# A change to a kernel

A Trainium2 kernel in raw Bass. Each change is traced through the code before it is run; then its result is given, and at the end why.

## The inputs

From the reference program:

~~~python
kernel_name = 'mk_conv_attn_hybrid_d4_conv_nchw512_r4_17e2eb'
~~~

The reference program's inputs, by name, type and shape:

~~~text
x: float32 [2, 128, 32, 32]
L0_conv_bn1_g: float32 [128]
L0_conv_bn1_b: float32 [128]
L0_conv_bn2_g: float32 [128]
L0_conv_bn2_b: float32 [128]
L0_conv_qw: float32 [8, 16, 16]
L0_conv_kw: float32 [8, 16, 16]
L0_conv_vw: float32 [8, 16, 16]
L0_conv_out_w: float32 [128, 128]
L0_conv_out_b: float32 [128]
L0_conv_off_dw_w: float32 [16, 1, 6, 6]
L0_conv_off_dw_b: float32 [16]
L0_conv_off_pw_w: float32 [2, 16]
L0_conv_cpb_w1: float32 [2, 32]
L0_conv_cpb_b1: float32 [32]
L0_conv_cpb_w2: float32 [32, 32]
L0_conv_cpb_b2: float32 [32]
L0_conv_cpb_w3: float32 [32, 1]
L0_conv_cpb_b3: float32 [1]
L0_conv_mlp_w1: float32 [512, 128]
L0_conv_mlp_b1: float32 [512]
L0_conv_mlp_w2: float32 [128, 512]
L0_conv_mlp_b2: float32 [128]
L1_conv_gn_w: float32 [128]
L1_conv_gn_b: float32 [128]
L1_conv_wq: float32 [128, 128]
L1_conv_bq: float32 [128]
L1_conv_wk: float32 [128, 128]
L1_conv_bk: float32 [128]
L1_conv_wv: float32 [128, 128]
L1_conv_bv: float32 [128]
L1_conv_wo: float32 [128, 128]
L1_conv_bo: float32 [128]
L2_attn_W_qkv: float32 [128, 384]
L2_attn_rel_table: float32 [257, 16]
L2_attn_W_out: float32 [128, 128]
L2_attn_b_out: float32 [128]
L2_ffn_W1: float32 [512, 128]
L2_ffn_b1: float32 [512]
L2_ffn_W2: float32 [512, 512]
L2_ffn_b2: float32 [512]
L2_ffn_W3: float32 [128, 512]
L2_ffn_b3: float32 [128]
L3_attn_Wq: float32 [64, 128]
L3_attn_Wk: float32 [64, 128]
L3_attn_Wv: float32 [128, 128]
L3_attn_Wg: float32 [128, 128]
L3_attn_Wgk1: float32 [16, 128]
L3_attn_Wgk2: float32 [64, 16]
L3_attn_bgk2: float32 [64]
L3_attn_g_norm_w: float32 [32]
L3_attn_Wo: float32 [128, 128]
L3_ffn_expert_sel: float32 [32, 128]
L3_ffn_keys: float32 [32, 128, 32]
L3_ffn_values: float32 [32, 32, 128]
~~~

## The kernel

This version passes the check below. Parts that the changes do not touch are left out, as marked.

~~~python
from contextlib import ExitStack
import numpy as np
import concourse.bass as bass
from concourse import mybir
F32 = mybir.dt.float32
I32 = mybir.dt.int32
ALU = mybir.AluOpType
ACT = mybir.ActivationFunctionType
AX = mybir.AxisListType
P = 128
NB = 2
PIX = 1024
T = NB * PIX
# ... lines 14 to 16 left out
class Stage:
# ... lines 18 to 22 left out
    def sb(self, name, shape, dt=F32):
        return self.ctx.enter_context(self.nc.sbuf_tensor(name, shape, dt))
    def sem(self, name):
        if name not in self.sems:
            self.sems[name] = self.nc.alloc_semaphore("%s_%d" % (name, self.number))
        return self.sems[name]
    def block(self):
        block = self.ctx.enter_context(self.nc.Block())
# ... lines 31 to 45 left out
        self.eng, self.sem, self.n = eng, sem, 0
# ... lines 47 to 50 left out
def bc(ap, axis, n):
    shape = list(ap.shape)
    ap = ap.unsqueeze(axis)
    shape.insert(axis, n)
    return ap.broadcast_to(shape)
# ... lines 56 to 67 left out
class Weights:
    def __init__(self, tile, at):
        self.tile, self.at = tile, at
    def __getitem__(self, name):
        c, rows, n = self.at[name]
        return self.tile[0:rows, c:c + n]
HEADS = 8
DH = 16
HW = 32
HK = 8
KEYS = HK * HK
# ... lines 79 to 81 left out
PAIRS = HEADS // 2
BATCHES = 8
HALF = PIX // 2
# ... lines 85 to 91 left out
def l0_pack(w):
# ... lines 93 to 122 left out
    p.add("cpb_b2", np.tile(L("cpb_b2"), 4).reshape(P, 1))
    p.add("cpb_b3", np.tile(L("cpb_b3"), P).reshape(P, 1))
    rows = np.arange(P)
# ... lines 126 to 135 left out
    p.add("minus_x", -(rows % HW + 0.5).astype(np.float32).reshape(P, 1))
    p.add("minus_y", np.stack([-(4 * c + rows // HW + 0.5) for c in range(8)], axis=1).astype(np.float32))
    return p
def mlp_pack(w):
# ... lines 140 to 142 left out
        p.add(n, L(n).reshape(P, 1))
    p.add("mlp_w1", L("mlp_w1").T)
# ... lines 145 to 158 stand in the diff
        negb2 = st.sb("sc_negb2", [P, 1])
        block = st.block()
# ... lines 161 to 167 stand in the diff
    H1R = WORK[:, RING + 6 * 2 * HALF:RING + 12 * 2 * HALF].rearrange("p (s u q) -> p s u q", s=3, q=HALF)
    return B, H1R
def image(v):
    return v.rearrange("p u (y x) -> p u y x", x=HW)
def place(c):
    return c // 8, c // 4 % 2, c % 4
def rows_sum(pool, A, B, H1R, c):
# ... lines 175 to 180 stand in the diff
    for j in range(4):
        for u in range(4):
            ins = pe.matmul(PS[32 * u:32 * u + 32, j], second_layer(W, j),
# ... lines 184 to 190 stand in the diff
    s1 = sb("l0_s1", [P, 1])
    part = lambda at, n: SPARE[:, at:at + n]
    XN = part(0, T)
    XT = part(2048, NB * 8 * P).rearrange("p (c k) -> p c k", k=P)
    TAP = part(4096, PE_TAPS * P).rearrange("p (t o) -> p t o", o=P)
    ACCS = part(8192, 2 * P).rearrange("p (k y b x) -> p k y b x", k=2, b=NB, y=HK)
    qpad = part(9472, 4 * 10 * NB * PADW).rearrange("p (f y b x) -> p f y b x", f=4, b=NB, x=PADW)
    ones = sb("l0_ones", [P, P])
# ... lines 199 to 215 stand in the diff
    CONV, ZED, GRID_X, GRID_Y, KVB, IDLE = 4, 5, 6, 4, 6, 7
    XT_BANK = (6, 7, 0, 1)
    KCOL = NB * P
# ... lines 219 to 222 left out
    @block.gpsimd
    def _(pool):
# ... lines 225 to 240 stand in the diff
        dve.memset(busy, 1.0).then_inc(sem("busy"), 1)
        dve.wait_ge(first, 16)
        link(dve.tensor_scalar(s1[:], W["bn1_g"], BN_SCALE, None, ALU.mult))
        for b in range(NB):
            dve.wait_ge(x_in[b], 16)
            c = slice(b * PIX, (b + 1) * PIX)
            dve.tensor_scalar(XN[:, c], X[:, c], s1[:, 0:1], W["bn1_b"], ALU.mult, ALU.add).then_inc(sem("xn"), 1)
        dve.tensor_tensor(TAP, bc(W["ident"], 1, PE_TAPS), bc(W["off_dw_w"][:, 0:PE_TAPS], 2, P), ALU.mult
# ... lines 249 to 260 left out
        for name in ("conv_even", "conv_odd"):
            dve.wait_ge(sem(name), (TAPS - PE_TAPS) // 2)
        dve.tensor_tensor(ACCS[:, 0], ACCS[:, 0], ACCS[:, 1], ALU.add).then_inc(sem("conv_dve"), 1)
        dve.wait_ge(rest, 16)
        dve.tensor_scalar(negb2[:], W["cpb_b2"], -1.0, None, ALU.mult).then_inc(sem("negb2"), 1)
        dve.wait_ge(sem("tanh"), 1)
        link(dve.scalar_tensor_tensor(V[:], V[:], 4.0, W["kgrid"], ALU.mult, ALU.add))
# ... lines 268 to 320 stand in the diff
            act.dma_start(X[:, b * PIX:(b + 1) * PIX], x_dram[b].rearrange("c h w -> c (h w)")).then_inc(x_in[b], 16)
        act.wait_ge(sem("border"), 1)
        for n in range(NCH):
            act.wait_ge(sem("q"), n + 1)
            act.activation(inner(n), PS[:, n].rearrange("p (y f x) -> p y f x", f=4, x=HW),
                           ACT.Copy).then_inc(sem("q_in"), 1)
        for n in range(NCH):
            act.activation(Q[:, n * CH:(n + 1) * CH], PS[:, n], ACT.Copy).then_inc(sem("q_flat"), 1)
        for n in range(2):
            act.wait_ge(sem("xt"), n + 1)
            act.activation(turned(n), PS[:, XT_BANK[n]], ACT.Copy).then_inc(sem("xt_act"), 1)
        act.wait_ge(sem("conv"), 1)
        act.activation(off[:].rearrange("p b (y x) -> p y b x", x=HK),
                       PS[:, CONV, 0:NB * KEYS].rearrange("p (y b x) -> p y b x", b=NB, x=HK), ACT.Gelu,
                       bias=W["off_dw_b"]).then_inc(sem("off"), 1)
        act.wait_ge(sem("shift"), 1)
# ... lines 337 to 389 stand in the diff
                                   W["ident"])
            ins.then_inc(sem("xt"), 1)
        pe.wait_ge(sem("busy"), 1)
        for _ in range(5):
            keep_clock(busy[:, 0:P], busy)
# ... lines 395 to 398 left out
        turn(1)
        pe.wait_ge(sem("taps"), 1)
# ... lines 401 to 406 stand in the diff
        pe.wait_ge(rest, 16)
        pe.wait_ge(sem("off"), 1)
        for c in range(2):
            for b in range(NB):
                r = 32 * (NB * c + b)
                ins = pe.matmul(PS[r:r + 32, ZED, 0:KEYS], W["off_pw"][:, 32 * c:32 * c + 32], off[:, b], start=True,
                                stop=True, tile_position=(0, r), skip_group_check=True)
        ins.then_inc(sem("shift"), 1)
        pe.wait_ge(sem("q_flat"), NCH)
        turn(2)
        turn(3)
        pe.wait_ge(sem("xt_act"), 2)
        pe.wait_ge(sem("tanh"), 1)
        pe.wait_ge(sem("ones"), 1)
        pe.wait_ge(sem("spread"), 1)
        for c in range(2):
            for b in range(NB):
                r = 32 * (NB * c + b)
                ins = pe.matmul(PS[:, (GRID_Y if c else GRID_X) + b], ones[r:r + 32],
# ... lines 426 to 432 stand in the diff
                pe.wait_ge(sem("xt_dve"), 2)
            else:
                pe.wait_ge(sem("a"), g)
                pe.wait_ge(sem("b"), g)
            for c in range(2):
                for b in range(NB):
                    r = 32 * (NB * c + b)
                    f = F[r:r + 32]
                    if c:
                        f = f.rearrange("p (i r x) -> p r i x", i=2, r=2)
                    ins = pe.matmul(PS[:, NB * c + b], W["cpb_w1"][r:r + 32, g * P:(g + 1) * P], f, start=True, stop=True,
# ... lines 444 to 484 stand in the diff
    B, H1R = position_rows(WORK)
    at = lambda k, n: WORK[:, RING + k * 2 * HALF:RING + (k + n) * 2 * HALF]
    H2R = at(0, 3).rearrange("p (s j q) -> p s j q", s=3, q=HALF)
    H2M = at(3, 3).rearrange("p (s j q) -> p s j q", s=3, q=HALF)
    H1M = at(12, 4).rearrange("p (s u q) -> p s u q", s=2, q=HALF)
    RELU, MAX, ACC, NEGB = 4, 0, 6, 7
    rows = lambda half: slice(16 * half, 16 * half + 16)
    last_group = lambda n: 2 * (n % PAIRS) + 2
    @block.gpsimd
    def _(pool):
        for c in range(1, CYCLES):
            n, half, i = place(c)
            if c >= 3:
                pool.wait_ge(sem("x2_relu"), c - 2)
            if c % 8 == 0:
                pool.wait_ge(sem("a"), last_group(n))
                pool.wait_ge(sem("b"), last_group(n))
            if c == 2:
                pool.wait_ge(sem("sampled"), 8)
            rows_sum(pool, A, B, H1R, c).then_inc(sem("added"), 1)
    @block.scalar
    def _(act):
        def relu1(c, part):
            if c >= CYCLES:
                return
            act.wait_ge(sem("added"), c + 1)
            h = H1R[:, (c + 1) % 3, 2 * part:2 * part + 2]
            act.activation(h, h, ACT.Relu).then_inc(sem("relu"), 1)
        def relu2(c, part):
            act.wait_ge(sem("x2_relu" if part else "x1_relu"), c + 1)
            if c >= 2 - part:
# ... lines 516 to 524 stand in the diff
            relu2(c, 1)
            relu1(c + 2, 1)
    @block.vector
    def _(dve):
# ... lines 529 to 543 stand in the diff
            if c >= 2 - part:
                dve.wait_ge(sem("l3_max"), c - 1 + part)
            j = 0 if part else 2
            dve.tensor_tensor(image(H2M[:, (2 * c + part) % 3]), image(PS[:, MAX + j:MAX + j + 2]),
                              bc(NEGC[:, j:j + 2, n, i, rows(half)], 3, HW), ALU.max).then_inc(sem("h2_max"), 1)
        def tile_out(h):
            dve.wait_ge(sem("l3_max"), 4 * (h + 1))
            n, half = divmod(h, 2)
            d = bc(D[:, n, rows(half)], 2, HW)
# ... lines 553 to 561 stand in the diff
                dve.wait_ge(sem("d"), 1)
                dve.tensor_copy(D[:].rearrange("p n y -> p (n y)"), PS[:, ACC, 0:NB * PAIRS * HW]).then_inc(sem("d_out"), 1)
                dve.wait_ge(sem("d_out"), 1)
            max1(c + 1)
# ... lines 566 to 570 left out
    def _(pe):
# ... lines 572 to 580 stand in the diff
                                    W["cpb_w3"][:, (2 * i + 1) * HID:(2 * i + 2) * HID], NEGC[:, j, :, i],
                                    start=(i == 0), stop=(i == 3), tile_position=(0, 32 * j), skip_group_check=True)
            ins.then_inc(sem("d"), 1)
        def negb(n):
            b, q = divmod(n, PAIRS)
            if n:
                pe.wait_ge(sem("h1_max"), 8 * n)
            r = 32 * (NB + b)
            for low in range(2):
                k = 2 * q + low
                ins = pe.matmul(PS[:, NEGB, low * 256:low * 256 + 256], W["cpb_w1"][r:r + 32, k * P:(k + 1) * P],
                                F[r:r + 32].rearrange("p (i r x) -> p i r x", i=2, r=2)[:, :, 1], start=True,
                                stop=True, tile_position=(r, 0), skip_group_check=True)
            ins.then_inc(sem("negb"), 1)
        def layer2(j, bank, h):
            for u in range(4):
                ins = pe.matmul(PS[32 * u:32 * u + 32, bank], w2(j), h[32 * j:32 * j + 32, u], start=True, stop=True,
                                tile_position=(32 * j, 32 * u))
            return ins
        def layer2_relu(c, part):
            if part == 0:
                pe.wait_ge(sem("relu"), 2 * (c + 1))
# ... lines 603 to 605 left out
            layer2(2 * part + 1, RELU + 1, H1R[:, (c + 1) % 3]).then_inc(sem("x2_relu" if part else "x1_relu"), 1)
        def layer2_max(c, part):
            if part == 0:
                pe.wait_ge(sem("h1_max"), c + 1)
# ... lines 610 to 614 left out
        def query_keys(h):
            n, half = divmod(h, 2)
# ... lines 617 to 621 left out
            pe.matmul(PS[:, ACC], KM[:, b, 2 * q:2 * q + 2].rearrange("p g k -> p (g k)"),
                      Q[:, b * PIX + half * HALF:b * PIX + half * HALF + HALF], start=True, stop=False,
                      skip_group_check=True)
        def layer3_relu(c):
# ... lines 626 to 629 left out
            for j in range(4):
                ins = pe.matmul(PS[32 * j:32 * j + 32, ACC], W["cpb_w3"][:, 2 * i * HID:(2 * i + 1) * HID],
                                H2R[:, (2 * c + j // 2) % 3, j % 2], start=False, stop=False,
                                tile_position=(0, 32 * j), skip_group_check=True)
            ins.then_inc(sem("l3_relu"), 1)
        def layer3_max(c):
            i = c % 4
            pe.wait_ge(sem("h2_max"), 2 * (c + 1))
            for j in range(4):
                ins = pe.matmul(PS[32 * j:32 * j + 32, ACC], W["cpb_w3"][:, (2 * i + 1) * HID:(2 * i + 2) * HID],
# ... lines 640 to 649 stand in the diff
            if c % 8 == 7 and c + 1 < CYCLES:
                negb((c + 1) // 8)
# ... lines 652 to 658 left out
        layer3_max(CYCLES - 1)
# ... lines 660 to 666 stand in the diff
        mx = sb("at_max", [P, 8])
        E = sb("at_e", [P, 3, 8, KEYS])
        den = sb("at_den", [P, 2, 8])
# ... lines 670 to 675 stand in the diff
        def _(sp):
            loads(sp)
        @block.tensor
        def _(pe):
# ... lines 680 to 685 left out
            def back(s):
# ... lines 687 to 689 left out
                for t in range(4):
                    ins = pe.transpose(PS[:, 2 + s % 2, t * P:(t + 1) * P],
                                       E[:, s % 3, 2 * t:2 * t + 2].rearrange("p g k -> p (g k)"), W["ident"])
# ... lines 693 to 702 stand in the diff
                if 1 <= s <= TILES:
# ... lines 704 to 711 left out
        def _(dve):
            link = Chain(dve, sem("dve_chain"))
            def shift(s):
# ... lines 715 to 719 left out
                dve.tensor_tensor(E[:, s % 3], t, bc(mx[:], 2, KEYS), ALU.subtract).then_inc(sem("shifted"), 1)
# ... lines 721 to 737 left out
        def _(pool):
            for s in range(TILES):
                pool.wait_ge(sem("inverse"), s + 1)
                pool.tensor_tensor(E[:, s % 3], E[:, s % 3], bc(rden[:, s % 2], 2, KEYS), ALU.mult
# ... lines 742 to 747 stand in the diff
                    e = E[:, s % 3].rearrange("p g k -> p (g k)")
                    act.activation(e, e, ACT.Exp).then_inc(sem("exp"), 1)
                if s >= 1:
# ... lines 751 to 753 left out
                    act.activation(PT[:, (s - 1) % 2], PS[:, 2 + (s - 1) % 2], ACT.Copy).then_inc(sem("pt"), 1)
            for n in range(NCH):
                act.wait_ge(sem("valued"), 16 if n >= 2 else 8)
                act.activation(ATT[:, n * CH:(n + 1) * CH], PS[:, 4 + n], ACT.Copy).then_inc(sem("att"), 1)
def l0_mlp(nc, X, PS, W, loads):
    with ExitStack() as ctx:
        st = Stage(nc, ctx)
        sb, sem = st.sb, st.sem
        s2 = sb("ml_s2", [P, 1])
        XN = sb("ml_xn", [P, T])
        H = sb("ml_h", [P, 2, 4, CH])
        block = st.block()
# ... lines 766 to 792 left out
                    pe.wait_ge(sem("added"), n - 1)
# ... lines 794 to 811 left out
ITILES = PIX // P
# ... lines 813 to 824 left out
        st = Stage(nc, ctx)
        sb, sem = st.sb, st.sem
# ... lines 827 to 848 left out
        block = st.block()
# ... lines 850 to 921 left out
                act.wait_ge(sem("vt"), n + 1)
                act.activation(Vt[:, 4 * n:4 * n + 4].rearrange("p c k -> p (c k)"), PS[:, n],
                               ACT.Copy).then_inc(sem("vt_out"), 1)
# ... lines 925 to 964 left out
                ins.then_inc(sem("vt"), 1)
            pe.wait_ge(sem("k_out"), NCH)
            pe.wait_ge(sem("vt_out"), 4)
# ... lines 968 to 1010 left out
def layer_norm(nc, name, X, XN, PS, centre, mean, eps, loads=None):
    with ExitStack() as ctx:
        st = Stage(nc, ctx)
        sb, sem = st.sb, st.sem
        SQ = sb(name + "_sq", [P, 2, CH])
        R = sb(name + "_r", [P, T])
        block = st.block()
# ... lines 1018 to 1073 left out
        st = Stage(nc, ctx)
        sb, sem = st.sb, st.sem
# ... lines 1076 to 1087 left out
        block = st.block()
# ... lines 1089 to 1095 left out
RUNS = (((0, 2), (9, 2)), ((0, 3), (10, 1)), ((1, 3), (5, 1)), ((2, 3), (5, 1)), ((5, 3), (11, 1)), ((5, 4),), ((5, 4),),
# ... lines 1097 to 1100 left out
PROJECTED = ("q", "q", "q", "q") + ("d",) * 8 + ("q", "q", "q", "q") + ("d",) * 8 + ("k", "x") * 4 + ("v",) * 4
# ... lines 1102 to 1104 left out
    sem = st.sem
# ... lines 1106 to 1111 left out
    flat = lambda v: v.rearrange("p s k -> p (s k)")
    index = lambda g: PROJECTED[:g].count(PROJECTED[g])
# ... lines 1114 to 1218 left out
    sem = st.sem
# ... lines 1220 to 1223 left out
    place = lambda s: (s // ITILES, s // ITILES % NB, s % ITILES)
    head = lambda i: HEAD_ORDER[i // NB]
    last = lambda s: 0 <= s < ALL and s % GT == GT - 1
    def rows(h, a):
        r = 32 * ((h // 2 + 2 * a) % 4)
        return r, slice(r, r + 32)
# ... lines 1230 to 1458 left out
    p.add("ident", np.tile(np.eye(NB * NODES, dtype=np.float32), (2, 1)))
    return p
def l2_guess(nc, X, O, PS, W, NORM, Y0, Y):
    with ExitStack() as ctx:
        st = Stage(nc, ctx)
        sb, sem = st.sb, st.sem
        N = NB * NODES
# ... lines 1466 to 1477 left out
        F = sb("g_f", [N, P])
        MOVED, STEPS, FIRST, OUT = 5, (0, 1, 2, 6), (6, 7, 0, 5), 2
        both = lambda v: v.rearrange("p (b n) -> p b n", b=NB)
        block = st.block()
# ... lines 1482 to 1487 left out
            dve.scalar_tensor_tensor(X0[:], PS[:, 1, 0:NB], NORM["b_out"], X[:, 0:T:PIX], ALU.add, ALU.add
                                     ).then_inc(sem("x0_out"), 1)
# ... lines 1490 to 1514 left out
                    dve.scalar_tensor_tensor(x, PS[:, OUT], NORM["b_out"], x, ALU.add, ALU.add).then_inc(sem("x_out"), 1)
# ... lines 1516 to 1537 left out
            def keep_clock():
                pe.matmul(PS[0:N, 7, 0:HALF_H], W["w2"][:, 0:N], W["w2"][:, 0:HALF_H], start=True, stop=True)
# ... lines 1540 to 1614 left out
        st = Stage(nc, ctx)
        sb, sem = st.sb, st.sem
        Z = sb("s_z", [P, 2, CH])
        KS = sb("s_k", [P, 2, CH])
        S = sb("s_sum", [P, T])
# ... lines 1620 to 1631 left out
        block = st.block()
# ... lines 1633 to 1650 left out
            def keep_clock(n):
                for _ in range(n):
                    pe.matmul(PS[:, 3], W["w2"][:, 0:P], W["w2"][:, 0:CH], start=True, stop=True)
# ... lines 1654 to 1764 left out
                                                  ).then_inc(sem("part"), 1)
                            else:
                                dve.wait_ge(sem("part"), it + 1)
# ... lines 1768 to 1799 left out
GLOW = 16
# ... lines 1801 to 1825 left out
        st = Stage(nc, ctx)
        sb, sem = st.sb, st.sem
        low = sb("ga_low", [GLOW, T])
        KP = sb("ga_k", [P, PIX])
        z = sb("ga_z", [P, PIX])
        mag = sb("ga_mag", [P, PIX])
# ... lines 1832 to 1835 left out
        rest = sb("ga_rest", [P, PIX])
        block = st.block()
# ... lines 1838 to 1849 left out
                          stop=True).then_inc(sem("low"), 1)
# ... lines 1851 to 1866 left out
                act.wait_ge(sem("low"), n + 1)
# ... lines 1868 to 1882 left out
            act.wait_ge(sem("rest"), 1)
# ... lines 1884 to 1914 left out
                              ALU.subtract).then_inc(sem("rest"), 1)
# ... lines 1916 to 1927 left out
        st = Stage(nc, ctx)
        sb, sem = st.sb, st.sem
        KDM = sb("gb_kdm", [P, 2, CPT, P])
        S = sb("gb_s", [P, PIX // GC + 1, P])
        AM = sb("gb_a", [P, 2, NB, GH, P])
        block = st.block()
# ... lines 1934 to 1976 left out
                pe.transpose(PS[:, t % 2, 0:P], KD[:, t * P:(t + 1) * P], W["ident"]).then_inc(sem("turned"), 1)
# ... lines 1978 to 2021 left out
        st = Stage(nc, ctx)
        sb, sem = st.sb, st.sem
# ... lines 2024 to 2026 left out
        block = st.block()
# ... lines 2028 to 2068 left out
def l3_attention(nc, X, XN, PS, W, loads):
    with ExitStack() as ctx:
        sb = lambda name, shape: ctx.enter_context(nc.sbuf_tensor(name, shape, F32))
        OT = sb("gl_o", [P, T])
        with ExitStack() as inner:
            own = lambda name, shape: inner.enter_context(nc.sbuf_tensor(name, shape, F32))
# ... lines 2075 to 2086 left out
TT = T // P
# ... lines 2088 to 2097 left out
    p.add("index", np.tile(np.arange(EXPERTS, dtype=np.float32), (P, 1)))
    return p
def l3_experts(nc, X, XN, PS, W, out_dram, stored):
    with ExitStack() as ctx:
        st = Stage(nc, ctx)
        sb, sem = st.sb, st.sem
# ... lines 2104 to 2114 left out
        ACC, CHOICE, TURNED, GATES = 4, 4, 5, 6
        quarter = lambda n: slice(32 * n, 32 * n + 32)
        block = st.block()
        @block.tensor
        def _(pe):
            def select():
                for n in range(NCH):
                    ins = pe.matmul(PS[quarter(n), CHOICE], W["select"], XN[:, n * CH:(n + 1) * CH], start=True, stop=True,
                                    tile_position=(0, 32 * n), skip_group_check=True)
# ... lines 2124 to 2151 left out
            every, low, high = range(NCH), range(2), range(2, NCH)
# ... lines 2153 to 2159 left out
            pe.wait_ge(sem("weights"), 1)
            turn(GATES, lambda t: GW[:, 4 * t:4 * t + 4].rearrange("p n e -> p (n e)"), "turned_back")
            pe.wait_ge(sem("spread"), NCH)
# ... lines 2163 to 2194 left out
        def _(pool):
            for n in range(NCH):
                own = W["ident"][quarter(n), quarter(n)]
                pool.tensor_copy(SPREAD[quarter(n)], bc(own, 2, EH)).then_inc(sem("spread"), 1)
        @block.vector
        def _(dve):
# ... lines 2201 to 2209 left out
            index = bc(W["index"], 1, TT)
# ... lines 2211 to 2213 left out
            dve.tensor_tensor(GW[:], SEL[:], hit[:, 0], ALU.mult).then_inc(sem("weights"), 1)
# ... lines 2215 to 2221 left out
                dve.tensor_tensor(x, PS[:, ACC + n], x, ALU.add).then_inc(sem("added"), 1)
        @block.sync
        def _(sp):
            for n in range(NCH):
                sp.wait_ge(sem("added"), n + 1)
                b, half = divmod(n, 2)
# ... lines 2228 to 2231 left out
def build(nc, x_dram, packs, offsets, out_dram):
    with ExitStack() as ctx:
        sb = lambda name, shape: ctx.enter_context(nc.sbuf_tensor(name, shape, F32))
        sem = lambda name: ctx.enter_context(nc.semaphore(name))
        X = sb("residual", [P, T])
        PS = ctx.enter_context(nc.psum_tensor("banks", [P, 8, CH], F32))
        x_in, stored = [sem("x_in_%d" % b) for b in range(NB)], sem("stored")
        def columns(*names):
            return max(packs[name].shape[1] for name in names)
        def send(sp, name, tile):
            sp.dma_start(tile[:, 0:columns(name)], packs[name]).then_inc(arrived[name], 16)
        arrived = {name: sem("arrived_" + name) for name in packs}
        shared = sb("pack_mlp_l3a", [P, columns("mlp", "l3a")])
        with ExitStack() as l0:
            tile = l0.enter_context(nc.sbuf_tensor("pack_l0", [P, packs["l0"].shape[1]], F32))
            W = Weights(tile, offsets["l0"])
            split, rest = offsets["l0"]["kw"][0], sem("arrived_l0_rest")
            def load_l0(sp):
                sp.dma_start(tile[:, 0:split], packs["l0"][:, 0:split]).then_inc(arrived["l0"], 16)
                for b in range(NB):
                    sp.wait_ge(x_in[b], 16)
                sp.dma_start(tile[:, split:], packs["l0"][:, split:]).then_inc(rest, 16)
                send(sp, "mlp", shared)
# ... lines 2255 to 2261 stand in the diff
                SALL = AS[:, :-1].rearrange("p n (h q) -> p (n h) q", q=HALF)
# ... lines 2263 to 2272 stand in the diff
        with ExitStack() as l1:
            tile = l1.enter_context(nc.sbuf_tensor("pack_l1", [P, columns("l1")], F32))
            def send_l1_l2(sp):
# ... lines 2276 to 2278 left out
                sp.wait_ge(arrived["l1"], 16)
            def send_l3a(sp):
                send(sp, "l3a", shared)
                sp.wait_ge(arrived["l2a"], 16)
# ... lines 2283 to 2286 left out
        def l2f_ready(sp):
            sp.wait_ge(arrived["l2f"], 16)
        def l3a_ready(sp):
            sp.wait_ge(arrived["l3a"], 16)
        def send_l3f(sp):
            send(sp, "l3f", l2f)
        def l3f_ready(sp):
            sp.wait_ge(arrived["l3f"], 16)
        W = pack("l2a", l2a)
# ... lines 2296 to 2299 left out
        X = X2
        W = pack("l3a", shared)
        layer_norm(nc, "l3a_norm", X, XN, PS, W["centre"], W["mean"], W["eps"], send_l3f)
        l3_attention(nc, X, XN, PS, W, l3f_ready)
        W = pack("l3f", l2f)
# ... lines 2305 to 2308 left out
def kernel(**inputs):
# ... lines 2310 to 2315 left out
    for name, lay_out in PACKS:
        p = lay_out(w)
        a = arrays["pack_dram_" + name] = p.array()
        packs[name] = nc.dram_tensor("pack_dram_" + name, a.shape, F32, kind="ExternalInput").ap()
# ... lines 2320 to 2323 left out
~~~

## The check

Each version is built for the chip and then run in the instruction-level simulator with its race detector on. The run must end, and the outputs must be finite and agree with the reference within bounds. A version can fail by a data race, a semaphore race, a deadlock, NaN or inf, wrong values, a read of memory that it has not written, or a refusal by the build. The simulator fills memory that was never written with NaN and refuses most reads of bytes that still belong to an earlier tile. The race detector takes semaphore waits and drains, with what follows from them, as order. Queue order serves between TensorE's matmuls and transposes, except in the row-tile case below; on another engine it does not order a compute instruction's write after an earlier compute instruction's read, whatever the distance. It also counts as data races, when nothing orders them, two engines on one PSUM bank and 32-partition quadrant, reads included; two matmuls from different row tiles of one tiling mode into one bank and quadrant; and two Pool instructions in which different Q7 cores both read or both write the same 16 partitions, the cores being counted from each operand's start partition. A wait on an engine's compute instruction covers its earlier compute instructions. Most reads of SBUF or PSUM bytes last written under another tensor's name are refused, padding included.

## Change 1, to the kernel above

~~~diff
--- before.py
+++ after.py
@@ -145,14 +145,11 @@
     p.add("mlp_b1", L("mlp_b1").reshape(4, P).T)
     p.add("mlp_w2", L("mlp_w2").T.reshape(4, P, P).transpose(1, 0, 2))
     return p
-PE_TAPS = 12
-ON_POOL = (0, 2, 4)
-ON_DVE = (1, 3, 5, 7, 6)
+PE_TAPS = 16
 CYCLES = NB * PAIRS * 2 * 4
 RING = NB * PAIRS * 4 * P
-UNIT_ORDER = ("u0", "u1", "s1", "u2", "s0", "u3", "s3", "u4", "s2", "u5", "s5", "u6", "s4", "u7", "s7", "s6")
-SAMPLE_ORDER = tuple(int(x[1]) for x in UNIT_ORDER if x[0] == "s")
-def l0_bias(nc, X, PS, W, first, rest, loads, KM, VT, Q, A, WORK, F, SALL, x_in, x_dram):
+UNIT_ORDER = ("u0", "u1", "s0", "u2", "s1", "u3", "s2", "u4", "s3", "u5", "s4", "u6", "s5", "u7", "s6", "s7")
+def l0_bias(nc, X, PS, W, first, rest, loads, KM, VM, Q, A, WORK, F, SALL, x_in, x_dram):
     with ExitStack() as ctx:
         st = Stage(nc, ctx)
         NEGC = st.sb("sc_negc", [P, 4, NB * PAIRS, 4, HW])
@@ -161,7 +158,7 @@
         @block.sync
         def _(sp):
             loads(sp)
-        l0_prepare(st, block, X, PS, W, first, rest, KM, VT, Q, A, WORK, F, NEGC, negb2, x_in, x_dram)
+        l0_prepare(st, block, X, PS, W, first, rest, KM, VM, Q, A, WORK, F, NEGC, negb2, x_in, x_dram)
         l0_scores(st, block, PS, W, KM, Q, A, WORK, F, NEGC, SALL)
 def position_rows(WORK):
     B = WORK[:, 0:2 * RING].rearrange("p (r n i x) -> p r n i x", r=2, n=NB * PAIRS, i=4)
@@ -175,6 +172,11 @@
     n, half, i = place(c)
     b = B[:, 0, n, i].rearrange("p (u y) -> p u y", y=HW)[:, :, 16 * half:16 * half + 16]
     return pool.tensor_tensor(image(H1R[:, (c + 1) % 3]), bc(A[:, n, 8 * i:8 * i + 4], 2, 16), bc(b, 3, HW), ALU.add)
+def rows_max(dve, PS, A, WORK, c):
+    n, half, i = place(c)
+    H1M = WORK[:, RING + 12 * 2 * HALF:RING + 16 * 2 * HALF].rearrange("p (s u q) -> p s u q", s=2, q=HALF)
+    b = PS[:, 7].rearrange("p (i u y) -> p i u y", i=4, u=4)[:, i, :, 16 * half:16 * half + 16]
+    return dve.tensor_tensor(image(H1M[:, c % 2]), bc(b, 3, HW), bc(A[:, n, 8 * i + 4:8 * i + 8], 2, 16), ALU.max)
 def second_layer(W, j):
     return W["cpb_w2"][32 * j:32 * j + 32]
 def row_offsets(pe, PS, W, B, b):
@@ -184,7 +186,7 @@
                             B[32 * j:32 * j + 32, 1, PAIRS * b:PAIRS * b + PAIRS, :, HW * u:HW * u + HW], start=True,
                             stop=True, tile_position=(32 * j, 32 * u))
     return ins
-def l0_prepare(st, block, X, PS, W, first, rest, KM, VT, Q, A, WORK, F, NEGC, negb2, x_in, x_dram):
+def l0_prepare(st, block, X, PS, W, first, rest, KM, VM, Q, A, WORK, F, NEGC, negb2, x_in, x_dram):
     sb, sem = st.sb, st.sem
     B, H1R = position_rows(WORK)
     SPARE = WORK[:, 2 * RING:]
@@ -199,17 +201,16 @@
     off = sb("l0_off", [P, NB, KEYS])
     V = sb("l0_v", [P, KEYS])
     px = sb("l0_px", [P, KEYS])
-    spread = sb("l0_spread", [P, HEADS, KEYS])
+    spread = part(6144, HEADS * KEYS).rearrange("p (g k) -> p g k", g=HEADS)
     hx = sb("l0_hx", [P, GCOLS])
     hy = sb("l0_hy", [P, 2, GCOLS])
     wt = sb("l0_wt", [P, 2, GCOLS])
     kv = sb("l0_kv", [P, NB, KEYS])
-    vm = hx[:].rearrange("p (b g k) -> p b g k", b=NB, g=HEADS)
     sel = sb("l0_sel", [P, 4, 16])
     own = sb("l0_own", [P, 16])
-    pos = sb("l0_pos", [P, 16, HW])
-    mag = sb("l0_mag", [P, HALF])
-    sgn = sb("l0_sgn", [P, HALF])
+    pos = part(6656, HALF).rearrange("p (k x) -> p k x", x=HW)
+    mag = part(7168, HALF)
+    sgn = part(7680, HALF)
     busy = hy[:, 0, 0:2 * P]
     inner = lambda n: qpad[:, :, 1 + n % 2 * 4:5 + n % 2 * 4, n // 2, 1:1 + HW].rearrange("p f y x -> p y f x")
     flat2 = lambda v: v.rearrange("p a n -> p (a n)")
@@ -225,16 +226,11 @@
         pool.memset(ones[:], 1.0).then_inc(sem("ones"), 1)
         pool.memset(qpad[:], 0.0).then_inc(sem("border"), 1)
         pool.wait_ge(sem("hx"), 1)
-        for c in ON_POOL:
-            pool.wait_ge(sem("hat"), c // 2 + 1)
-            if c:
-                pool.wait_ge(sem("sampled"), SAMPLE_ORDER.index(c - 2) + 1)
-            pool.tensor_tensor(wt[:, 0], hx[:], hy[:, 0], ALU.mult).then_inc(sem("wt_pool"), 1)
-            if c == 2:
-                pool.wait_ge(sem("conv"), 1)
-                pool.wait_ge(sem("a"), 2)
-                pool.wait_ge(sem("b"), 2)
-                rows_sum(pool, A, B, H1R, 0).then_inc(sem("added"), 1)
+        for c in range(8):
+            pool.wait_ge(sem("hat"), c + 1)
+            if c >= 2:
+                pool.wait_ge(sem("sampled"), c - 1)
+            pool.tensor_tensor(wt[:, c % 2], hx[:], hy[:, c % 2], ALU.mult).then_inc(sem("wt"), 1)
     @block.vector
     def _(dve):
         link = Chain(dve, sem("dve_chain"))
@@ -268,53 +264,45 @@
         link(dve.tensor_scalar(V[:], V[:], 2.0 / 7.0, -1.0, ALU.mult, ALU.add))
         link(dve.tensor_tensor(sel[:].rearrange("p t k -> p (t k)"), V[:], W["tmask"], ALU.mult))
         link(dve.tensor_reduce(own[:], sel[:].rearrange("p t k -> p k t"), AX.X, ALU.add))
-        dve.tensor_tensor(pos[:], W["qgrid"].rearrange("p (k x) -> p k x", x=HW), bc(own[:], 2, HW), ALU.subtract
+        dve.tensor_tensor(pos, W["qgrid"].rearrange("p (k x) -> p k x", x=HW), bc(own[:], 2, HW), ALU.subtract
                           ).then_inc(sem("pos"), 1)
         link(dve.tensor_scalar(px[:], V[:], 1.0, HW / 2.0, ALU.add, ALU.mult))
-        dve.tensor_tensor(spread[:], bc(px[:], 1, HEADS), bc(W["first"], 2, KEYS), ALU.mult).then_inc(sem("spread"), 1)
+        dve.tensor_tensor(spread, bc(px[:], 1, HEADS), bc(W["first"], 2, KEYS), ALU.mult).then_inc(sem("spread"), 1)
         for n in range(2, 4):
             dve.wait_ge(sem("xt"), n + 1)
             dve.tensor_copy(turned(n), PS[:, XT_BANK[n]]).then_inc(sem("xt_dve"), 1)
         dve.wait_ge(sem("logs"), 1)
-        dve.tensor_tensor(F[:], sgn[:], mag[:], ALU.mult).then_inc(sem("f"), 1)
+        dve.tensor_tensor(F[:], sgn, mag, ALU.mult).then_inc(sem("f"), 1)
         def a_out(g):
             dve.wait_ge(sem("ab"), g + 1)
             n, t = g // 2, g % 2 * 16
             dve.tensor_scalar(A[:, n::PAIRS, t:t + 16].rearrange("p b u x -> p b (u x)"), PS[:, 0:NB], W["cpb_b1"], None,
                               ALU.add).then_inc(sem("a"), 1)
-        def weights(c):
-            slot, n = c % 2, ON_DVE.index(c)
-            dve.wait_ge(sem("far_odd" if slot else "far_even"), c // 2 + 1)
-            if c >= 2:
-                dve.wait_ge(sem("sampled"), SAMPLE_ORDER.index(c - 2) + 1)
-            dve.tensor_scalar(wt[:, slot], hy[:, slot], -1.0, 1.0, ALU.mult, ALU.add).then_inc(sem("near"), 1)
-            dve.wait_ge(sem("hx"), 1)
-            dve.wait_ge(sem("near"), n + 1)
-            dve.scalar_tensor_tensor(wt[:, slot], wt[:, slot], 0.0, hx[:], ALU.max, ALU.mult).then_inc(sem("wt_dve"), 1)
-        for k in range(4):
-            a_out(2 * k)
-            weights(2 * k + 1)
-            a_out(2 * k + 1)
-        weights(6)
-        dve.wait_ge(sem("c"), 1)
-        dve.tensor_scalar(NEGC[:, 0:2, 0:PAIRS].rearrange("p j n i y -> p j (n i y)"), PS[:, 0:2], W["cpb_b2"], None,
-                          ALU.subtract).then_inc(sem("negc_dve"), 1)
+        def b_out(g):
+            n, i = g // 2, g % 2 * 2
+            dve.tensor_copy(B[:, :, n::PAIRS, i:i + 2].rearrange("p r b i x -> p b r (i x)"),
+                            PS[:, 2:2 + NB].rearrange("p b (r y) -> p b r y", r=2)).then_inc(sem("b"), 1)
+        for g in range(8):
+            a_out(g)
+            b_out(g)
+        dve.wait_ge(sem("a"), 2)
+        dve.wait_ge(sem("b"), 2)
+        rows_sum(dve, A, B, H1R, 0).then_inc(sem("added"), 1)
         dve.wait_ge(sem("sampled"), 8)
         got = PS[:, KVB, 0:KCOL].rearrange("p (b g k) -> p b g k", b=NB, g=2)
         link(dve.tensor_scalar(kv[:], got[:, :, 0], W["pmask"][:, 0:1], None, ALU.mult))
         dve.scalar_tensor_tensor(kv[:], got[:, :, 1], W["pmask"][:, 1:2], kv[:], ALU.mult, ALU.add).then_inc(sem("kv"), 1)
+        dve.wait_ge(sem("negb"), 1)
+        rows_max(dve, PS, A, WORK, 0).then_inc(sem("h1_max"), 1)
         dve.wait_ge(sem("k"), 1)
-        for b in range(NB):
-            m = bc(W["gmask"], 2, KEYS)
-            v = PS[:, KVB, KCOL + NB * KEYS + b * KEYS:KCOL + NB * KEYS + (b + 1) * KEYS]
-            dve.tensor_tensor(vm[:, b], bc(v, 1, HEADS), m, ALU.mult).then_inc(sem("vm"), 1)
-        dve.wait_ge(sem("c"), 2)
-        dve.tensor_scalar(NEGC[:, 0:2, PAIRS:].rearrange("p j n i y -> p j (n i y)"), PS[:, 0:2], W["cpb_b2"], None,
-                          ALU.subtract).then_inc(sem("negc_dve"), 1)
         for b in range(NB):
             m = bc(W["gmask"], 2, KEYS)
             dve.scalar_tensor_tensor(KM[:, b], bc(PS[:, KVB, KCOL + b * KEYS:KCOL + (b + 1) * KEYS], 1, HEADS), DH ** -0.5,
                                      m, ALU.mult, ALU.mult).then_inc(sem("km"), 1)
+        for b in range(NB):
+            m = bc(W["gmask"], 2, KEYS)
+            v = PS[:, KVB, KCOL + NB * KEYS + b * KEYS:KCOL + NB * KEYS + (b + 1) * KEYS]
+            dve.tensor_tensor(VM[:, b], bc(v, 1, HEADS), m, ALU.mult).then_inc(sem("km"), 1)
     @block.scalar
     def _(act):
         for b in range(NB):
@@ -337,53 +325,46 @@
         act.activation(V[:], PS[:, ZED, 0:KEYS], ACT.Tanh).then_inc(sem("tanh"), 1)
         act.preload_act_table_set("natural_log_exp_and_others")
         act.wait_ge(sem("pos"), 1)
-        flat = pos[:].rearrange("p k q -> p (k q)")
-        act.activation(mag[:], flat, ACT.Abs).then_inc(sem("mag"), 1)
-        act.activation(sgn[:], flat, ACT.Sign).then_inc(sem("mag"), 1)
+        flat = pos.rearrange("p k q -> p (k q)")
+        act.activation(mag, flat, ACT.Abs).then_inc(sem("mag"), 1)
+        act.activation(sgn, flat, ACT.Sign).then_inc(sem("mag"), 1)
         act.wait_ge(sem("mag"), 2)
-        act.activation(mag[:], mag[:], ACT.Ln, bias=1.0).then_inc(sem("logs"), 1)
+        act.activation(mag, mag, ACT.Ln, bias=1.0).then_inc(sem("logs"), 1)
         act.wait_ge(rest, 16)
         act.wait_ge(sem("grid"), 1)
         act.activation(hy[:, 0], flat2(PS[:, GRID_X:GRID_X + 2]), ACT.Abs, bias=W["minus_x"]).then_inc(sem("ax"), 1)
         act.wait_ge(sem("ax"), 1)
         act.activation(hx[:], hy[:, 0], ACT.Relu, bias=1.0, scale=-1.0).then_inc(sem("hx"), 1)
         act.wait_ge(sem("hx"), 1)
-        def distance(c):
-            slot = c % 2
-            if slot and c >= 3:
-                act.wait_ge(sem("near"), ON_DVE.index(c - 2) + 1)
-            elif c >= 2:
-                act.wait_ge(sem("wt_pool"), c // 2)
-            act.activation(hy[:, slot], flat2(PS[:, GRID_Y:GRID_Y + 2]), ACT.Abs, bias=W["minus_y"][:, c:c + 1]
-                           ).then_inc(sem("far_odd" if slot else "far_even"), 1)
-        def hat(c):
-            act.wait_ge(sem("far_even"), c // 2 + 1)
-            act.activation(hy[:, 0], hy[:, 0], ACT.Relu, bias=1.0, scale=-1.0).then_inc(sem("hat"), 1)
-        def b_out(g):
-            act.wait_ge(sem("ab"), g + 1)
-            n, i = g // 2, g % 2 * 2
-            act.activation(B[:, :, n::PAIRS, i:i + 2].rearrange("p r b i x -> p b r (i x)"),
-                           PS[:, 2:2 + NB].rearrange("p b (r y) -> p b r y", r=2), ACT.Copy).then_inc(sem("b"), 1)
-        for k in range(4):
-            distance(2 * k + 1)
-            b_out(2 * k)
-            distance(2 * k)
-            if 2 * k in ON_POOL:
-                hat(2 * k)
-            b_out(2 * k + 1)
+        for c in range(8):
+            if c >= 2:
+                act.wait_ge(sem("wt"), c - 1)
+            act.activation(hy[:, c % 2], flat2(PS[:, GRID_Y:GRID_Y + 2]), ACT.Abs, bias=W["minus_y"][:, c:c + 1]
+                           ).then_inc(sem("ay"), 1)
+            act.wait_ge(sem("ay"), c + 1)
+            act.activation(hy[:, c % 2], hy[:, c % 2], ACT.Relu, bias=1.0, scale=-1.0).then_inc(sem("hat"), 1)
         act.wait_ge(sem("negb2"), 1)
-        for b in range(NB):
+        def negated(b):
             act.wait_ge(sem("c"), b + 1)
-            act.activation(NEGC[:, 2:4, PAIRS * b:PAIRS * b + PAIRS].rearrange("p j n i y -> p j (n i y)"), PS[:, 2:4],
-                           ACT.Identity, bias=negb2[:]).then_inc(sem("negc_act"), 1)
-        for n in range(2):
-            act.wait_ge(sem("vt"), n + 1)
-            act.activation(VT[:, 4 * n:4 * n + 4].rearrange("p c k -> p (c k)"), PS[:, GRID_Y + n],
-                           ACT.Copy).then_inc(sem("vt_out"), 1)
+            act.activation(NEGC[:, :, PAIRS * b:PAIRS * b + PAIRS].rearrange("p j n i y -> p j (n i y)"), PS[:, 0:4],
+                           ACT.Identity, bias=negb2[:]).then_inc(sem("negc"), 1)
+        negated(0)
+        act.wait_ge(sem("added"), 1)
+        for part in range(2):
+            h = H1R[:, 1, 2 * part:2 * part + 2]
+            act.activation(h, h, ACT.Relu).then_inc(sem("relu"), 1)
+        negated(1)
     @block.tensor
     def _(pe):
         def keep_clock(stationary, moving):
             pe.matmul(PS[:, IDLE, 0:2 * P], stationary, moving, start=True, stop=True)
+        def negb():
+            r = 32 * NB
+            for low in range(2):
+                ins = pe.matmul(PS[:, IDLE, low * 256:low * 256 + 256], W["cpb_w1"][r:r + 32, low * P:(low + 1) * P],
+                                F[r:r + 32].rearrange("p (i r x) -> p i r x", i=2, r=2)[:, :, 1], start=True,
+                                stop=True, tile_position=(r, 0), skip_group_check=True)
+            ins.then_inc(sem("negb"), 1)
         def turn(n):
             for j in range(4):
                 ins = pe.transpose(PS[:, XT_BANK[n], j * P:(j + 1) * P], XN[:, (4 * n + j) * P:(4 * n + j + 1) * P],
@@ -401,6 +382,8 @@
         pe.wait_ge(sem("q_in"), NCH)
         for t in range(PE_TAPS):
             pe.matmul(PS[:, CONV, 0:NB * KEYS], TAP[:, t], tap(t), start=(t == 0), stop=False)
+        for _ in range(2):
+            keep_clock(W["ident"], busy)
         pe.wait_ge(sem("conv_dve"), 1)
         pe.matmul(PS[:, CONV, 0:NB * KEYS], W["ident"], ACCS[:, 0].rearrange("p y b x -> p (y b x)"), start=False, stop=True
                   ).then_inc(sem("conv"), 1)
@@ -426,7 +409,6 @@
                                 spread[r:r + 32].rearrange("p g k -> p (g k)"), start=True, stop=True,
                                 tile_position=(r, 0))
         ins.then_inc(sem("grid"), 1)
-        pe.wait_ge(sem("hx"), 1)
         def units(g):
             if g == 0:
                 pe.wait_ge(sem("f"), 1)
@@ -444,41 +426,34 @@
                                     tile_position=(r, 0))
             ins.then_inc(sem("ab"), 1)
         def sample(c):
-            if c in ON_DVE:
-                pe.wait_ge(sem("wt_dve"), ON_DVE.index(c) + 1)
-            else:
-                pe.wait_ge(sem("wt_pool"), c // 2 + 1)
+            pe.wait_ge(sem("wt"), c + 1)
             for b in range(NB):
                 for q in range(PAIRS):
                     r = 32 * q
                     ins = pe.matmul(PS[r:r + 32, KVB, b * P:(b + 1) * P], XT[:, b * 8 + c, r:r + 32],
                                     wt[:, c % 2, b * CH + q * P:b * CH + (q + 1) * P],
-                                    start=(c == SAMPLE_ORDER[0] and b == 0), stop=(c == SAMPLE_ORDER[-1]),
+                                    start=(c == 0 and b == 0), stop=(c == 7),
                                     tile_position=(0, r), skip_group_check=True)
             ins.then_inc(sem("sampled"), 1)
         for what in UNIT_ORDER:
             if what[0] == "u":
                 units(int(what[1]))
+                if what == "u0":
+                    pe.wait_ge(sem("hx"), 1)
                 keep_clock(W["ident"], W["cpb_w1"][:, 0:2 * P])
             else:
                 sample(int(what[1]))
         pe.wait_ge(sem("a"), 8)
         pe.wait_ge(sem("b"), 8)
         row_offsets(pe, PS, W, B, 0).then_inc(sem("c"), 1)
+        negb()
         pe.wait_ge(sem("kv"), 1)
         kflat = kv[:].rearrange("p b k -> p (b k)")
         pe.matmul(PS[:, KVB, KCOL:KCOL + NB * KEYS], W["kw"], kflat, start=True, stop=True, skip_group_check=True)
         pe.matmul(PS[:, KVB, KCOL + NB * KEYS:KCOL + 2 * NB * KEYS], W["vw"], kflat, start=True, stop=True,
                   skip_group_check=True).then_inc(sem("k"), 1)
-        pe.wait_ge(sem("negc_dve"), 1)
-        pe.wait_ge(sem("negc_act"), 1)
+        pe.wait_ge(sem("negc"), 1)
         row_offsets(pe, PS, W, B, 1).then_inc(sem("c"), 1)
-        pe.wait_ge(sem("vm"), NB)
-        for n in range(NB * PAIRS):
-            ins = pe.transpose(PS[:, GRID_Y + n // 4, (n % 4) * P:(n % 4 + 1) * P],
-                               vm[:, n // 4, 2 * (n % 4):2 * (n % 4) + 2].rearrange("p g k -> p (g k)"), W["ident"])
-            if n % 4 == 3:
-                ins.then_inc(sem("vt"), 1)
 def l0_scores(st, block, PS, W, KM, Q, A, WORK, F, NEGC, SALL):
     sb, sem = st.sb, st.sem
     D = sb("sc_d", [P, NB * PAIRS, HW])
@@ -516,9 +491,8 @@
                 act.wait_ge(sem("l3_relu"), c - 1 + part)
             act.activation(H2R[:, (2 * c + part) % 3], PS[:, RELU:RELU + 2], ACT.Relu,
                            bias=W["cpb_b2"]).then_inc(sem("h2_relu"), 1)
-        for c in range(2):
-            relu1(c, 0)
-            relu1(c, 1)
+        relu1(1, 0)
+        relu1(1, 1)
         for c in range(CYCLES):
             relu2(c, 0)
             relu1(c + 2, 0)
@@ -529,15 +503,12 @@
         def max1(c):
             if c >= CYCLES:
                 return
-            n, half, i = place(c)
             if c % 8 == 0:
-                dve.wait_ge(sem("a"), last_group(n))
+                dve.wait_ge(sem("a"), last_group(place(c)[0]))
             dve.wait_ge(sem("negb"), c // 8 + 1)
             if c >= 2:
                 dve.wait_ge(sem("x2_max"), c - 1)
-            b = PS[:, NEGB].rearrange("p (i u y) -> p i u y", i=4, u=4)[:, i, :, rows(half)]
-            a = A[:, n, 8 * i + 4:8 * i + 8]
-            dve.tensor_tensor(image(H1M[:, c % 2]), bc(b, 3, HW), bc(a, 2, 16), ALU.max).then_inc(sem("h1_max"), 1)
+            rows_max(dve, PS, A, WORK, c).then_inc(sem("h1_max"), 1)
         def max2(c, part):
             n, half, i = place(c)
             dve.wait_ge(sem("x2_max" if part else "x1_max"), c + 1)
@@ -553,9 +524,7 @@
             dve.scalar_tensor_tensor(SALL[:, h].rearrange("p (y x) -> p y x", x=HW),
                                      PS[:, ACC].rearrange("p (y x) -> p y x", x=HW), W["cpb_b3"], d, ALU.add,
                                      ALU.subtract).then_inc(sem("tile_out"), 1)
-        max1(0)
-        dve.wait_ge(sem("negc_act"), 2)
-        dve.wait_ge(sem("negc_dve"), 2)
+        dve.wait_ge(sem("negc"), 2)
         for c in range(CYCLES):
             max2(c, 0)
             if c == 0:
@@ -572,9 +541,7 @@
         def w2(j):
             return second_layer(W, j)
         def constants():
-            pe.wait_ge(sem("negc_dve"), 2)
-            pe.wait_ge(sem("negc_act"), 2)
-            pe.wait_ge(sem("km"), NB)
+            pe.wait_ge(sem("km"), 2 * NB)
             for i in range(4):
                 for j in range(4):
                     ins = pe.matmul(PS[32 * j:32 * j + 32, ACC, 0:NB * PAIRS * HW],
@@ -640,10 +607,10 @@
                                 H2M[:, (2 * c + 1 - j // 2) % 3, j % 2], start=False, stop=(i == 3),
                                 tile_position=(0, 32 * j), skip_group_check=True)
             ins.then_inc(sem("l3_max"), 1)
-        negb(0)
-        pe.wait_ge(sem("vt_out"), 2)
         for c in range(CYCLES):
             layer2_relu(c, 0)
+            if c == 0:
+                pe.wait_ge(sem("negc"), 2)
             layer2_max(c, 0)
             if c == 0:
                 constants()
@@ -660,7 +627,7 @@
 def reg_wait(eng, sem, value, passed):
     eng.wait_ge(sem, value)
     eng.sem_inc(passed, 1)
-def l0_attend(nc, X, PS, W, SALL, VT, loads):
+def l0_attend(nc, X, PS, W, SALL, VM, loads):
     with ExitStack() as ctx:
         st = Stage(nc, ctx)
         sb, sem = st.sb, st.sem
@@ -670,6 +637,7 @@
         rden = sb("at_rden", [P, 2, 8])
         PT = sb("at_pt", [P, 2, HALF])
         ATT = sb("at_att", [P, T])
+        VT = sb("at_vt", [P, NB * PAIRS, P])
         TILES = NB * PAIRS * 2
         block = st.block()
         @block.sync
@@ -693,10 +661,17 @@
                 ins.then_inc(sem("back"), 1)
             def values(s):
                 b, pair, half = s // 8, s // 2 % 4, s % 2
+                if s == 0:
+                    pe.wait_ge(sem("vt_out"), 2)
                 pe.wait_ge(sem("pt"), s + 1)
                 pe.matmul(PS[:, 4 + 2 * b + half], VT[:, b * PAIRS + pair], PT[:, s % 2], start=(pair == 0),
                           stop=(pair == PAIRS - 1)).then_inc(sem("valued"), 1)
             turn(0)
+            for n in range(NB * PAIRS):
+                ins = pe.transpose(PS[:, 6 + n // 4, (n % 4) * P:(n % 4 + 1) * P],
+                                   VM[:, n // 4, 2 * (n % 4):2 * (n % 4) + 2].rearrange("p g k -> p (g k)"), W["ident"])
+                if n % 4 == 3:
+                    ins.then_inc(sem("vt"), 1)
             for s in range(TILES + 2):
                 if s + 1 < TILES:
                     turn(s + 1)
@@ -742,6 +717,10 @@
                                    ).then_inc(sem("probs"), 1)
         @block.scalar
         def _(act):
+            for n in range(2):
+                act.wait_ge(sem("vt"), n + 1)
+                act.activation(VT[:, 4 * n:4 * n + 4].rearrange("p c k -> p (c k)"), PS[:, 6 + n], ACT.Copy
+                               ).then_inc(sem("vt_out"), 1)
             for s in range(TILES + 1):
                 if s < TILES:
                     act.wait_ge(sem("shifted"), s + 1)
@@ -2255,7 +2234,7 @@
             with ExitStack() as att:
                 own = lambda name, shape: att.enter_context(nc.sbuf_tensor(name, shape, F32))
                 KM = own("l0_km", [P, NB, HEADS, KEYS])
-                VT = own("l0_vt", [P, NB * PAIRS, P])
+                VM = own("l0_vm", [P, NB, HEADS, KEYS])
                 Q = own("l0_q", [P, T])
                 AS = own("l0_a_scores", [P, NB * PAIRS + 1, 2 * HALF])
                 A = AS[:, 1:].rearrange("p n (t x) -> p n t x", x=HW)
@@ -2263,10 +2242,10 @@
                 with ExitStack() as sc:
                     WORK = sc.enter_context(nc.sbuf_tensor("l0_work", [P, 20 * 2 * HALF], F32))
                     F = sc.enter_context(nc.sbuf_tensor("l0_f", [P, HALF], F32))
-                    l0_bias(nc, X, PS, W, arrived["l0"], rest, load_l0, KM, VT, Q, A, WORK, F, SALL, x_in, x_dram)
+                    l0_bias(nc, X, PS, W, arrived["l0"], rest, load_l0, KM, VM, Q, A, WORK, F, SALL, x_in, x_dram)
                 def mlp_ready(sp):
                     sp.wait_ge(arrived["mlp"], 16)
-                l0_attend(nc, X, PS, W, SALL, VT, mlp_ready)
+                l0_attend(nc, X, PS, W, SALL, VM, mlp_ready)
         def pack(name, tile):
             return Weights(tile, offsets[name])
         l2a, l2f = sb("pack_l2a", [P, columns("l2a")]), sb("pack_l2f_l3f", [P, columns("l2f", "l3f")])
~~~

### Trace

1. The diff, in order.
 - Constants: PE_TAPS goes 12 to 16, ON_POOL and ON_DVE go, and UNIT_ORDER has samples in order.
 - Signatures: VT becomes VM.
 - New `rows_max`: reads A and PSUM bank 7, writes H1M.
 - `spread`, `pos`, `mag` and `sgn` move into WORK at SPARE 6144 to 8192. `vm` goes.
 - Pool: all eight `wt` products on semaphore `wt`. `rows_sum` for c=0 leaves Pool.
 - Vector: all `a_out` and `b_out`, then `rows_sum(0)`, `kv`, `rows_max(0)`, KM and VM.
 - Scalar: hats for 8 slots, NEGC for all four j, first two relus.
 - Tensor: `negb()` added, two `keep_clock(W["ident"], busy)` added after the tap matmuls, the `hx` wait moved after u0, VT transposes removed.
 - l0_scores: first relu/max trips and waits adjusted.
 - l0_attend: VT built there through banks 6 and 7.
 - Caller: `l0_vm` replaces `l0_vt`.

2. Layout. RING = 2·4·4·128 = 4096, so SPARE starts at WORK column 8192. H1R is WORK 10240 to 16384, which is SPARE 2048 to 8192, with slots of 2048. Slot 1 is SPARE 4096 to 6144, slot 2 is 6144 to 8192, and slot 0 is 2048 to 4096. TAP now takes 16·128 = 2048 columns, 4096 to 6144, exactly slot 1. `spread` 6144 to 6656, `pos` to 7168, `mag` to 7680 and `sgn` to 8192 fill slot 2. Nothing overlaps among the temporaries, and XT (2048 to 4096) is slot 0. VM holds 2·8·64 = 1024 columns, as VT did.

3. Does `rows_sum(0)` overwrite TAP too early? It writes slot 1. Vector has already passed `dve.wait_ge(sem("tanh"), 1)`. Scalar reached tanh after `shift`, which Tensor raised after `off`, and `off` came after `conv`. The tap reads are finished.

4. Tap counts. `(TAPS - PE_TAPS) // 2` drops by 2 on each parity. The loops producing these counts are left out, so nothing is concluded there.

5. Bank use around the new `keep_clock` pair. `keep_clock` writes `PS[:, IDLE, 0:2 * P]` with IDLE = 7. `XT_BANK = (6, 7, 0, 1)`, so `turn(1)` transposes into bank 7, columns 0 to 511. Tensor's program now is: five `keep_clock` calls, some unprinted lines, `turn(1)`, `pe.wait_ge(sem("taps"), 1)`, `pe.wait_ge(sem("q_in"), NCH)`, 16 tap matmuls, then two `keep_clock` calls into bank 7, columns 0 to 255. Who reads what `turn(1)` left in bank 7? Scalar does, in `act.activation(turned(n), PS[:, XT_BANK[n]], ACT.Copy).then_inc(sem("xt_act"), 1)` with n = 1.

6. Is that read ordered before the new writes? Scalar's queue runs `q_in` copies, then `q_flat` copies, then the two `xt_act` copies. The last thing Tensor waits for from Scalar before the pair is `q_in` at NCH, which precedes the `xt_act` copies. The `taps` wait concerns the TAP product on Vector, not Scalar's read of bank 7. `pe.wait_ge(sem("xt_act"), 2)` stands only after `turn(2)` and `turn(3)`. Nothing orders the pair against Scalar's read, and no wait makes Scalar read later than the pair either: its wait is only `xt` ≥ 2, already met by `turn(1)`.

7. Consequence. As the Trainium skill's PSUM page states, a TensorE write and a ScalarE read on one bank and quadrant must be kept apart by a semaphore; a collision returns wrong data with an error. Besides that, if the pair lands first, two of the four transposed blocks of XN are lost and XT holds ident times busy. The five older calls are printed before `turn(1)`, so they do not have this position.

8. `busy` is `hy[:, 0, 0:2P]`, written by Vector and waited on through `busy` ≥ 1. Scalar writes `hy[:, 0]` later, after `grid`, which Tensor raises after the pair. The operand itself is sound.

9. The moved `hx` wait. Units(0) writes banks 0 to 3, guarded by `f` and `xt_dve` ≥ 2. The first write to bank 7 afterwards is the `keep_clock` after u0, and `if what == "u0": pe.wait_ge(sem("hx"), 1)` comes just before it. The first write to bank 6 is s0, later still. That closes.

10. Units against outs: Tensor waits `a` ≥ g and `b` ≥ g before reusing banks 0 to 3. Vector's `b_out(g)` follows its `ab` ≥ g+1 wait in `a_out(g)`, so it reads the finished banks.

11. Semaphore `added`. It was raised by Pool alone; now Vector raises it for c=0 and Pool for c=1 onward. Pool's c=1 has no wait in `rows_sum`'s loop (`c >= 3`, `c % 8 == 0`, `c == 2` all fail). After its last product, which needed `sampled` ≥ 6, Pool may add 1 before Vector's `rows_sum(0)`, which waits only on its own outs. Scalar's `act.wait_ge(sem("added"), 1)` can then be met by Pool's increment, and Scalar would touch H1R slot 1 unwritten by Vector. This is a second fault, a semaphore race, later in the program.

12. Does Pool's c=1 read A and B too soon? `sampled` ≥ 6 means s5, which follows u6, and u6 waited for `a` and `b` ≥ 6. The parts for n=0 are done.

13. `negb()` writes bank 7 after the last `keep_clock`, and both are Tensor instructions. `rows_max(0)` waits for `negb`. H1M slot 0 is SPARE 8192 to 10240, over ACCS and part of qpad, whose reads ended by `conv`. In l0_attend, banks 6 and 7 get values only from `values(s)` with b=1, after `vt_out` ≥ 2 at s=0. Both hold.

14. Ranking. The write of bank 7 by the two added `keep_clock` calls is unordered with Scalar's `xt_act` read on every schedule and comes early in the kernel. The two-source `added` race follows much later. The forecast is a data race on PSUM bank 7.

Verdict before the run: it fails with a data race (chance of passing: 2 in 100).

### Result

The version failed with a data race.

~~~text
PsumBankConflict: PSUM bank conflict (core 0): PE WRITE(banks) and the earlier Activation READ(banks) both use PSUM bank 7, partitions 0-31, and nothing orders them: the earlier instruction is Activation instruction #12 and engine PE is only synchronized with Activation instructions through #6.
Prior Instruction I-216 : ACT Activation wait:S[xt_0]>=2 out=[dt.float32@l0_work_set+10752:[[20480, 128], [1, 512]]] in=[dt.float32@banks_set+3584:[[4096, 128], [1, 512]], 0, 1, 0] func=ActivationFunctionType.Copy  update:S[xt_act_0]++1
Current Instruction I-313 :  PE Matmult out=[dt.float32@banks_set+3584:[[4096, 128], [1, 256]]] in=[dt.float32@l0_hy_set:[[2048, 128], [1, 256]], dt.float32@pack_l0_set+168:[[2726, 128], [1, 128]]] start_tensor_calc=True stop_tensor_calc=True tile_size=(128, 128) tile_position=(0, 0) 
~~~

## Trying a fix

Steps 5 and 6 found it: I-313 is the added `keep_clock` pair, I-216 the second `xt_act` copy, Activation #12, while PE is synchronized through #6. PE needs `xt_act` ≥ 2 before the pair. Step 11's `added` race needs Pool to wait for Vector's increment.

~~~diff
--- before.py
+++ after.py
@@ -383,4 +383,5 @@
         for t in range(PE_TAPS):
             pe.matmul(PS[:, CONV, 0:NB * KEYS], TAP[:, t], tap(t), start=(t == 0), stop=False)
+        pe.wait_ge(sem("xt_act"), 2)
         for _ in range(2):
             keep_clock(W["ident"], busy)
@@ -470,4 +471,6 @@
         for c in range(1, CYCLES):
             n, half, i = place(c)
+            if c == 1:
+                pool.wait_ge(sem("added"), 1)
             if c >= 3:
                 pool.wait_ge(sem("x2_relu"), c - 2)
~~~

The wait puts both bank 7 reads before the pair. Scalar's `xt_act` copies stand ahead of its `conv` wait, so no cycle forms. Pool's wait at c = 1 puts every Pool increment of `added` after Vector's, and Vector's `rows_sum` needs nothing from that Pool instruction. The remaining risk is a fault in the left-out convolution lines, whose tap counts changed, or one later that the early stop hid. Chance of passing: 82 in 100.

The patched version passed the check.

The try's "both bank 7 reads" counts one too many: with `XT_BANK = (6, 7, 0, 1)` the first `xt_act` copy reads bank 6, and only the second reads bank 7. The run confirms the two waits together; neither was run alone, no run had shown the `added` race, and the patched version was not run on a chip. The patch cures. Given up is the overlap of the clock pair with Scalar's `q_flat` and `xt_act` copies, and of Pool's sum for c = 1 with Vector's first. The later `pe.wait_ge(sem("xt_act"), 2)` is now redundant. The change otherwise stays.

## Why change 1 failed

The deciding rule is in the check's text and on the Trainium skill's PSUM page: two engines on one bank and quadrant need ordering. Before the change no pair stood after the tap matmuls, and the `xt_act` wait preceded the grid matmuls and later clock matmuls.

A chip would be exposed too: an overlap raises `PSUM_COLLISION` and mostly corrupts the read, and a pair that lands first replaces two of the four blocks with `busy` values.

The trace in hindsight. The forecast was right: steps 5 and 6 decided it by naming the bank and the `xt_act` wait that stands only after the pair.

Step 4 stopped at left-out lines, though the drop of 2 holds for either parity.

Step 11's second fault, two sources on `added`, was not reached by the failing run. By the code it is real: Pool's c = 1 increment is ordered neither after Scalar's wait nor after Vector's increment. In the patched version Pool first waits for `added` ≥ 1, which only Vector can supply at that point.

To carry over. When matmuls are added or moved, clock-keeping ones included, list the other engines' accesses to the PSUM bank and quadrants they write, and find what orders each one before or after them. For an earlier read, a wait on that read or on a later compute instruction of its engine serves, directly or through another engine; a wait on an earlier instruction of the reader's queue does not cover it.
